# A change to a kernel

A Trainium2 kernel in raw Bass. Each change is traced through the code before it is run; then its result is given, and at the end why.

## The inputs

From the reference program:

~~~python
kernel_name = 'mk_xattn_ffn_d1_seqx_r8_4ef74f'
~~~

The reference program's inputs, by name, type and shape:

~~~text
x: float32 [32, 128, 128]
ctx_1024: float32 [32, 128, 128]
mask_BxS2_bf1: bool [32, 128]
L0_xattn_Wq: float32 [128, 128]
L0_xattn_Wkv: float32 [256, 128]
L0_xattn_Wc: float32 [128, 128]
L0_ffn_router_w: float32 [8, 128]
L0_ffn_w1: float32 [8, 512, 128]
L0_ffn_b1: float32 [8, 512]
L0_ffn_w2: float32 [8, 128, 512]
L0_ffn_b2: float32 [8, 128]
~~~

## The kernel

This version passes the check below. Parts that the changes do not touch are left out, as marked.

~~~python
import math
from contextlib import ExitStack
import concourse.bass as bass
from concourse import mybir
F32 = mybir.dt.float32
BF16 = mybir.dt.bfloat16
U8 = mybir.dt.uint8
I32 = mybir.dt.int32
U32 = mybir.dt.uint32
ALU = mybir.AluOpType
ACT = mybir.ActivationFunctionType
AX = mybir.AxisListType
P = 128
BATCH, SEQ, D = 32, 128, 128
HEADS = 16
HD = D // HEADS
PAIRS = HEADS // 2
GB = 4
GROUPS = BATCH // GB
GT = GB * SEQ
EPS = 1e-5
EXPERTS, FF = 8, 512
FC = FF // P
HALF = P // 2
SLOT = 2 * HD
SIDE_ROW = 6 * SLOT
SHIFT_ROW = SIDE_ROW + 3
ROWS = SIDE_ROW + 6
Q_PARTS = (0, 0, 1, 1, 0, 2)
K_PARTS = (0, 1, 0, 1, 2, 0)
SLOTS = 8
SIDE = 6
PART_DMAS = len(Q_PARTS)
UNITS = HEADS // 4
LAG = 3
LAST_SLOT = BATCH + LAG + 1
ROUND = BATCH // GB
# ... lines 38 to 44 stand in the diff
REGION = TOKENS + P
ROW = D + 2
TILES = TOKENS * TOPK // P + EXPERTS - 1
FIRST_ROUNDS = 6
FIRST_BATCHES = FIRST_ROUNDS * GB
FIRST = FIRST_BATCHES * SEQ * TOPK // P - EXPERTS
REST = TILES - FIRST
OLD_TILES = FIRST + EXPERTS + 7
FIRST_GROUPS = FIRST_BATCHES // GB
FOUND_AT = OLD_TILES + 3
TRING = 12
WRING = 6
AHEAD = 2
BULK = 8
PADS_AT = 24
LAST_SENDS_AT = 8
DROPPED = 2 * TOKENS + 1
VW = 16
WIDE = D + EXPERTS
XT_AT = GB + 1
PROJ = P
GAP_STEP = 13
PICKED_STEP = 12
RANKS_STEP = 14
# ... lines 69 to 73 left out
def bf16_parts(value):
    import numpy as np
    rest, parts = np.float32(value), []
    for _ in range(3):
# ... lines 78 to 82 left out
def xattn_ffn(nc, x, ctx_t, mask, mask_t, wq_t, wkv_t, wc_t, router_t, w1_t, b1, w2_t, b2, out):
    stack = ExitStack()
    with stack:
# ... lines 86 to 92 left out
        xs = xw[:, :, 0:D]
        logits = xw[:, :, D:WIDE]
        x_t = sb("x_t", [P, GT])
        mask_rows8 = sb("mask_rows8", [GROUPS, GT], U8)
        mask_rows = sb("mask_rows", [GROUPS, GT], BF16)
# ... lines 98 to 136 left out
        key_terms, query_terms = (t[0:GROUPS, :].bitcast(BF16)[:, 0:SLOTS * GT].rearrange("g (s t) -> g s t", s=SLOTS)
# ... lines 138 to 152 left out
        place_i = sb("place_i", [P, TOPK, BATCH], I32)
# ... lines 154 to 156 left out
        before = sb("before", [P, P], BF16)
        ones_b = sb("ones_b", [P, P], BF16)
        rows_out = [sb(f"rows_out{i}", [P, GB, TOPK, ROW]) for i in range(RR)]
        masked, tmp8 = ([sb(f"{name}{i}", [P, GB, EXPERTS]) for i in range(RR)] for name in ("masked", "tmp8"))
        chosen = [sb(f"chosen{i}", [P, TOPK, GB, EXPERTS]) for i in range(RR)]
        top = [[sb(f"top{k}_{i}", [P, GB]) for i in range(RR)] for k in range(TOPK)]
        index, gap, scaled_gap, ratio = ([sb(f"{name}{i}", [P, GB]) for i in range(RR)] for name in ("index", "gap", "scaled_gap", "ratio"))
        row_f = [sb(f"row_f{i}", [P, TOPK, GB]) for i in range(RR)]
        row_i = [sb(f"row_i{i}", [P, TOPK, GB], U32) for i in range(RR)]
        picked = sb("picked", [P, BATCH, EXPERTS], BF16)
        round_sum = sb("round_sum", [P, EXPERTS])
        carry = sb("carry", [P, ROUND + 1, EXPERTS], BF16)
# ... lines 169 to 180 left out
        found = [take(BATCH * D).rearrange("p (b d) -> p b d", b=BATCH) for _ in range(TOPK)]
        assert 2 * BATCH * D == 4 * SW
        xg = [take(ROW) for _ in range(TRING)]
        lone = carve(take(2 * TOKENS // P + FIRST + 2 * TILES + 8 * EXPERTS + 2 * EXPERTS * (TOKENS // P) + 12 * EXPERTS + 1
                          + 2 * max(FIRST * EXPERTS, REST * 2 * EXPERTS) + 2 * FIRST)[0:1])
        tile_lim, tile_no = lone(2 * TOKENS // P), lone(FIRST)
        expert_of, start_of = (lone(TILES).bitcast(I32) for _ in range(2))
        count, done, earlier, ceil_new = (lone(EXPERTS) for _ in range(4))
        floor_ceil = lone(2 * EXPERTS).rearrange("p (e k) -> p e k", k=2)
        ends = [lone(2 * EXPERTS) for _ in range(2)]
# ... lines 191 to 194 left out
        passed, passed2 = (lone(max(FIRST * EXPERTS, REST * 2 * EXPERTS)) for _ in range(2))
# ... lines 196 to 209 left out
        first_total_ps, total_ps = feed[:, GT - EXPERTS:GT], tail[:, GT - EXPERTS:GT]
# ... lines 211 to 215 left out
        key_terms_d = nc.dram_tensor("key_terms_d", [GROUPS, 2, SLOTS, GT], BF16, kind="Internal").ap()
        query_terms_d = nc.dram_tensor("query_terms_d", [GROUPS, 2, SLOTS, GT], BF16, kind="Internal").ap()
        mask_d = nc.dram_tensor("mask_d", [GROUPS, GT], BF16, kind="Internal").ap()
        dispatch_d = nc.dram_tensor("dispatch_d", [EXPERTS * REGION + P, ROW], F32, kind="Internal").ap()
        result_d = nc.dram_tensor("result_d", [TOPK * TOKENS, D], F32, kind="Internal").ap()
# ... lines 221 to 246 left out
        ranks_set = sem("ranks_set")
# ... lines 248 to 265 left out
        q_split = sem("q_split")
# ... lines 267 to 269 left out
        v_copied = sem("v_copied")
# ... lines 271 to 298 left out
        carried = sem("carried")
        offset_made = sem("offset_made")
        ranks_done = sem("ranks_done")
        total_done = sem("total_done")
# ... lines 303 to 307 left out
        table_steps = sem("table_steps")
# ... lines 309 to 321 left out
        found_loaded = [sem(f"found_loaded{i}") for i in range(GROUPS)]
        found_added = sem("found_added")
        out_stored = sem("out_stored")
        assert EXPERTS == GROUPS
# ... lines 326 to 334 left out
        def routed(eng, r, n):
            eng.wait_ge(route_steps[r % RR], ROUTE_STEPS * (r // RR) + n)
        def batches(r):
            return slice(GB * r, GB * (r + 1))
        def rows_gone(eng, r):
            eng.wait_ge(rows_sent[r % RR], 16 * TOPK * GB * (r // RR + 1))
        def feeding(s, lag):
            g, off = divmod(s + lag, GB)
            return g if off == 0 and 2 <= g < GROUPS else None
        def turning(s):
            g, off = divmod(s - XT_AT, GB)
            return g if off == 0 and 0 <= g < GROUPS else None
        def routing(s, lag):
            r, off = divmod(s - ROUTE_AT - lag, GB)
            return r if off == 0 and 0 <= r < ROUND - 1 else None
# ... lines 350 to 355 left out
        def table_values(engine, row, t, high):
            return nc.values_load_multi_w_load_instructions(row[0:1, t:min(t + BULK, FIRST if t < FIRST else TILES)], engines=(engine,),
                                                            min_val=0, max_val=high,
                                                            skip_runtime_bounds_check_because="counts of at most TOKENS rows bound it")[1]
        found_d = result_d.rearrange("(k p b) d -> k p b d", k=TOPK, b=BATCH)
        block = stack.enter_context(nc.Block())
        @block.sync
        def _(sp):
            sp.dma_start(xs[:, 0:GB, :], x[:, 0:GB, :]).then_inc(x_loaded[0], 16)
# ... lines 365 to 378 left out
            def load_part(g, part, side):
# ... lines 380 to 382 left out
                else:
                    sp.wait_ge(q_split, 4 * g + (1, 3, 4)[part])
# ... lines 385 to 393 left out
            sp.dma_start(xs[:, GB:2 * GB, :], x[:, GB:2 * GB, :]).then_inc(x_loaded[1], 16)
# ... lines 395 to 406 left out
            sp.dma_start(xs[:, 2 * GB:4 * GB, :], x[:, 2 * GB:4 * GB, :]).then_inc(x_loaded[2], 16)
# ... lines 408 to 417 left out
            sp.dma_start(xs[:, 4 * GB:, :], x[:, 4 * GB:, :]).then_inc(x_loaded[3], 16)
# ... lines 419 to 460 left out
            sp.wait_ge(table_steps, FIRST_STEPS)
# ... lines 462 to 466 left out
            for r in range(FIRST_ROUNDS - RR, FIRST_ROUNDS):
                rows_gone(sp, r)
            for t in range(TILES):
                if t == PADS_AT:
                    sp.wait_ge(table_steps, PADS_STEP)
# ... lines 472 to 476 left out
                if t == FIRST:
                    sp.wait_ge(table_steps, TABLE_STEPS)
# ... lines 479 to 488 left out
            def store_out(g):
                part = slice(GB * g, GB * (g + 1))
                sp.wait_ge(found_added, 2 * (g + 1))
                sp.dma_start(out[:, part, :], xs[:, part, :]).then_inc(out_stored, 16)
            for g in range(FIRST_GROUPS - 1):
                store_out(g)
            for r in range(TRING):
                sp.wait_ge(y_sent[r], 16 * ((TILES - 1 - r) // TRING + 1))
            for g in range(FIRST_GROUPS, GROUPS):
                part = slice(GB * g, GB * (g + 1))
                for k in range(TOPK):
                    sp.dma_start(found[k][:, part, :], found_d[k, :, part, :]).then_inc(found_loaded[g], 16)
            for g in range(FIRST_GROUPS - 1, GROUPS):
                store_out(g)
            sp.wait_ge(out_stored, 16 * GROUPS)
        @block.gpsimd
        def _(pool):
# ... lines 506 to 533 left out
            def scale_rows(g):
# ... lines 535 to 539 left out
                nc.gpsimd.tensor_tensor(xq[:], xs[:, part, :], scale, ALU.mult).then_inc(xq_ready, 1)
# ... lines 541 to 559 left out
            split_low(0, qrest, qpart, q_split)
# ... lines 561 to 566 left out
            split_low(1, qrest, qpart, q_split)
# ... lines 568 to 570 left out
            def constants():
                nc.gpsimd.iota(iota_i[:], [[1, EXPERTS]], base=EXPERTS, channel_multiplier=0).then_inc(iotas_made, 1)
                nc.gpsimd.iota(place_i[:], [[TOKENS, TOPK], [1, BATCH]], base=0, channel_multiplier=BATCH).then_inc(iotas_made, 1)
# ... lines 574 to 576 left out
                nc.gpsimd.memset(ones_b[:], 1.0).then_inc(ranks_set, 1)
                nc.gpsimd.memset(before[:], 1.0).then_inc(before_set, 1)
                pool.wait_ge(before_set, 1)
                nc.gpsimd.affine_select(out=before[:], in_=before[:], compare_op=ALU.is_gt, fill=0.0, base=0,
                                        pattern=[[1, P]], channel_multiplier=-1).then_inc(ranks_set, 1)
# ... lines 582 to 590 left out
            def place_rows(r):
                if r >= RR:
                    rows_gone(pool, r - RR)
                for k in range(TOPK):
# ... lines 595 to 599 left out
            def scale_gap(r):
                routed(pool, r, GAP_STEP)
# ... lines 602 to 606 left out
            def send_ready(r):
                routed(pool, r, ROUTE_STEPS)
                pool.wait_ge(rows_placed, TOPK * (r + 1))
                pool.wait_ge(rows_normed, GB * (r + 1))
                pool.wait_ge(rows_copied, r + 1)
            def send_row(r, n):
                k, b = divmod(n, GB)
# ... lines 614 to 616 left out
            def pace(s, u):
                if s < BATCH:
                    pool.wait_ge(max_taken, UNITS * s + u)
                elif s - LAG < BATCH:
# ... lines 621 to 627 left out
            for s in range(LAST_SLOT + 1):
# ... lines 629 to 642 left out
                g = feeding(s, 5)
                if g is not None:
                    split_low(g, krest, kpart, k_split)
                g = feeding(s, 3)
                if g is not None:
                    split_low(g, qrest, qpart, q_split)
                r = routing(s, 1)
                if r is not None:
                    row_scale(r)
                r = routing(s, 2)
                if r is not None:
                    place_rows(r)
                r = routing(s, 3)
                if r is not None:
                    scale_gap(r)
                    if r >= FIRST_ROUNDS:
                        share_ratio(r)
                n = 0
                for lag, count in SENDS.items():
                    r = routing(s, 3 + lag)
                    if r is not None and r < FIRST_ROUNDS - 1:
                        for _ in range(count):
                            n += 1
# ... lines 666 to 673 stand in the diff
                    copy_rows(r)
            for _ in range(TOPK * GB):
                send_next(FIRST_ROUNDS)
            row_scale(ROUND - 1)
            place_rows(ROUND - 1)
            scale_gap(ROUND - 1)
            share_ratio(ROUND - 1)
            def between(t):
                n, off = divmod(t - LAST_SENDS_AT, 3)
                if off == 0 and 0 <= n < TOPK * GB:
                    send_next(ROUND - 1)
            def store_tile(t, r, first=False):
                if not first:
                    pool.wait_ge(wait_taken, t)
                pool.wait_ge(y_gated, t + 1)
                nc.gpsimd.tensor_tensor(wait_taker[:], zero[:], zero[:], ALU.add).then_inc(wait_taken, 1)
                nc.gpsimd.indirect_dma_start(
                    out=result_d, out_offset=bass.IndirectOffsetOnAxis(ap=xg[r][:, D + 1:D + 2].bitcast(U32), axis=0),
                    in_=y_out[r][:], in_offset=None, bounds_check=TOPK * TOKENS - 1,
                    oob_is_err=False).then_inc(y_sent[r], 16)
            for t in range(TILES):
                store_tile(t, t % TRING, t == 0)
                between(t)
            assert all(sent[r] == TOPK * GB for r in range(ROUND))
        @block.scalar
        def _(act):
# ... lines 700 to 716 left out
            def split_q(g, bank):
# ... lines 718 to 720 left out
                nc.scalar.activation(qpart[0][:], bank[:], ACT.Copy).then_inc(q_split, 1)
            def split_q_rest(g):
                act.wait_ge(q_split, 4 * g + 2)
                nc.scalar.activation(qpart[1][:], qrest[:], ACT.Copy).then_inc(q_split, 1)
            def copy_v(g):
# ... lines 726 to 729 left out
                nc.scalar.activation(values_at[g % 2][:, :, :, 0:HD],
                                     feed[:].rearrange("p (x h d) -> p x h d", h=2, d=HD), ACT.Copy).then_inc(v_copied, 1)
# ... lines 732 to 738 left out
            def copy_xt(g):
                act.wait_ge(xt_turned, g + 1)
                if g:
                    act.wait_ge(proj_done, GB * g)
                nc.scalar.activation(x_t[:], heads[:], ACT.Copy).then_inc(xt_copied, 1)
# ... lines 744 to 763 left out
            def norm_row(r, b):
# ... lines 765 to 769 left out
                nc.scalar.activation(rows_out[r % RR][:, b, 0, 0:D], xs[:, n, :], ACT.Identity, bias=offset[:, n:n + 1],
# ... lines 771 to 782 left out
            split_k_rest(0)
            split_q(0, prep)
            split_q_rest(0)
            copy_xqt(1, heads)
            split_k(1, tail)
            split_k_rest(1)
            split_q(1, heads)
            split_q_rest(1)
            for s in range(LAST_SLOT + 1):
                e, a, p = s - LAG, s - LAG - 1, s - LAG - 2
                if 0 <= e < BATCH:
                    exp(e, 0)
                g = feeding(s, 6)
                if g is not None:
                    split_k(g, feed)
                g = feeding(s, 5)
                if g is not None:
                    copy_xqt(g, feed)
                g = feeding(s, 4)
                if g is not None:
                    split_q_rest(g)
                r = routing(s, 3)
                if r is not None:
# ... lines 806 to 813 stand in the diff
                    copy_shift(s - 1, p if p >= 0 else None)
                if 0 <= p < BATCH:
                    copy_yt(p)
                if s == 2:
                    act.wait_ge(router_centred, 1)
                    nc.scalar.activation(y_t[:], heads[:, 0:D], ACT.Copy).then_inc(router_set, 1)
                    nc.scalar.activation(ident_wide[:, D:WIDE], heads[:, D:WIDE], ACT.Copy).then_inc(router_set, 1)
                if s == 3:
                    act.wait_ge(router_through, 1)
# ... lines 823 to 828 stand in the diff
                g = feeding(s, 5)
                if g is not None:
                    split_q(g, feed)
                if s % GB == 1 and s // GB < GROUPS:
                    copy_v(s // GB)
                r = routing(s, 3)
                if r is not None and r < FIRST_ROUNDS:
                    share_ratio(r)
                if 0 <= e < BATCH:
                    exp(e, 3)
                if 0 <= p < BATCH:
                    residual(p)
                r = routing(s, 1)
                if r is not None:
                    norm_row(r, 0)
                r = routing(s, 2)
                if r is not None:
                    norm_row(r, 1)
                    norm_row(r, 2)
            def copy_xg(t, i):
                act.wait_ge(xg_turned, t + 1)
                nc.scalar.activation(xg_t[i], xg_ps[i], ACT.Copy).then_inc(xg_copied, 1)
            def gelu(t, i):
# ... lines 852 to 856 left out
            def load_found(t):
                g, k = divmod(t - FOUND_AT, TOPK)
# ... lines 859 to 862 left out
                act.dma_start(found[k][:, part, :], found_d[k, :, part, :]).then_inc(found_loaded[g], 16)
            copy_xg(0, 0)
            for t in range(TILES):
                if t + 1 < TILES:
# ... lines 867 to 872 left out
                if FOUND_AT <= t < FOUND_AT + TOPK * FIRST_GROUPS:
                    load_found(t)
            gate_y(TILES - 1, (TILES - 1) % 2, (TILES - 1) % TRING)
        @block.tensor
        def _(pe):
# ... lines 878 to 927 left out
            def attend(n):
                pe.wait_ge(exp_done, UNITS * (n + 1))
                pe.wait_ge(v_copied, n // GB + 1)
# ... lines 931 to 940 left out
            def turn_x(g, n):
                pe.wait_ge(y_ready, n)
                for b in range(GB):
                    last = nc.tensor.transpose(heads[:, b * SEQ:(b + 1) * SEQ], xs[:, GB * g + b, :], ident)
                last.then_inc(xt_turned, 1)
# ... lines 946 to 963 left out
            def rank(r):
                routed(pe, r, PICKED_STEP)
                if r:
                    pe.wait_ge(carried, r)
                nc.tensor.matmul(rank_ps[r], before[:], picked[:, batches(r), :].rearrange("p b e -> p (b e)"), start=True, stop=False)
                for j in range(1, GB):
                    own = picked[:, GB * r:GB * (r + 1) - j, :].rearrange("p b e -> p (b e)")
                    nc.tensor.matmul(rank_ps[r][:, j * EXPERTS:], ones_b[:], own, start=False, stop=False)
                nc.tensor.matmul(rank_ps[r], ones_b[:],
                                 carry[:, r, :].rearrange("p (o e) -> p o e", o=1).to_broadcast([P, GB, EXPERTS]),
                                 start=False, stop=True).then_inc(ranks_done, 1)
            def centre_router():
                pe.wait_ge(out_weights_loaded, 16)
                pe.wait_ge(q_split, 6)
                nc.tensor.transpose(heads[:, 0:D], wc_sb, ident)
                pe.wait_ge(router_loaded, 16)
                nc.tensor.matmul(heads[:, D:WIDE], centre[:], router_sb[:], start=True, stop=True).then_inc(router_centred, 1)
            def route_outputs():
                pe.wait_ge(router_set, 2)
                nc.tensor.matmul(heads[:, 0:EXPERTS], y_t[:], ident_wide[:, D:WIDE], start=True, stop=True).then_inc(router_through, 1)
            pe.wait_ge(ident_made, 3)
            pe.wait_ge(q_weights_loaded, 16)
            nc.tensor.matmul(heads[:, 0:D], centre[:], wq_sb[:], start=True, stop=True).then_inc(wq_centred, 1)
            pe.wait_ge(kv_loaded, 16)
            project_k(0, feed)
            turn_xq(0, prep)
            pe.wait_ge(wq_copied, 1)
            project_q(0, prep)
            project_k(1, tail)
            turn_xq(1, heads)
            project_q(1, heads)
            for s in range(LAST_SLOT + 1):
                m, e = s if s < BATCH else None, s - LAG if 0 <= s - LAG < BATCH else None
                a, p = s - LAG - 1, s - LAG - 2
                if m is not None and m % GB == 0:
                    stack_ready(pe, m // GB)
# ... lines 1000 to 1007 stand in the diff
                    project_k(g, feed)
                g = feeding(s, 5)
                if g is not None:
# ... lines 1011 to 1026 stand in the diff
                    attend(a)
                if 0 < s <= BATCH:
                    if s == 1:
                        pe.wait_ge(q_split, 2)
                    turn_shift(s - 1, p if p >= 0 else None)
# ... lines 1032 to 1037 stand in the diff
                if s % GB == 1 and s // GB < GROUPS:
                    g = s // GB
                    pe.wait_ge(q_split, 4 * min(g + 1, GROUPS - 1) + 2)
                    if g == 0:
                        pe.wait_ge(k_split, 2)
# ... lines 1043 to 1052 stand in the diff
                    route_outputs()
                scores(m, e, 3)
                if 0 <= a < BATCH:
                    if a == 0:
                        pe.wait_ge(wide_set, 1)
                    if turning(s) is not None:
                        pe.wait_ge(xt_copied, turning(s) + 1)
                    turn_heads(a)
                if 0 <= p < BATCH:
                    project_y(p)
            def turn_tile(t, i, r, first=False):
                pe.wait_ge(xg_loaded[r], ring_count(t, r))
                if not first:
                    pe.wait_ge(xg_copied, t)
                nc.tensor.transpose(xg_ps[i], xg[r][:, 0:D], ident[:]).then_inc(xg_turned, 1)
            def up(t, i):
                pe.wait_ge(w1_loaded[t % WRING], 16 * (t // WRING + 1))
                pe.wait_ge(xg_copied, t + 1)
                if t >= 2:
                    pe.wait_ge(bias_added, t - 1)
                for c in range(FC):
                    last = nc.tensor.matmul(up_ps[i][:, c * P:(c + 1) * P], w1_ring[t % WRING][:, c * P:(c + 1) * P],
                                            xg_t[i], start=True, stop=True)
# ... lines 1076 to 1085 left out
            def between(t):
                if t == 1:
                    rank(ROUND - 1)
                if t == 4:
                    pe.wait_ge(carried, ROUND)
                    routed(pe, ROUND - 1, RANKS_STEP)
                    nc.tensor.matmul(total_ps, ones_b[:], carry[:, ROUND, :], start=True, stop=True).then_inc(total_done, 1)
            pe.wait_ge(resid_done, BATCH)
            pe.wait_ge(table_steps, FIRST_STEPS)
# ... lines 1095 to 1097 left out
            for t in range(TILES):
                up(t, t % 2)
                if t + 1 < TILES:
# ... lines 1101 to 1103 left out
                if t == FIRST:
                    pe.wait_ge(table_steps, TABLE_STEPS)
# ... lines 1106 to 1108 left out
            down(TILES - 1, (TILES - 1) % 2, experts[in_bulk(TILES - 1)])
        @block.vector
        def _(dve):
# ... lines 1112 to 1116 left out
            def row_stats(first, end):
                for n in range(first, end):
                    nc.vector.bn_stats(stats[:, n, :], xs[:, n, :]).then_inc(ln_stats, 1)
            def row_moments(part):
# ... lines 1121 to 1123 left out
                nc.vector.tensor_tensor(moment_sum[:, at], stats[:, at, 2], stats[:, at, 5], ALU.add).then_inc(ln_moments, 1)
# ... lines 1125 to 1127 left out
                nc.vector.tensor_scalar(moment_sum[:, at], moment_sum[:, at], 1.0 / D, EPS,
                                        ALU.mult, ALU.add).then_inc(ln_moments, 1)
                dve.wait_ge(ln_moments, 4 * part + 4)
                nc.vector.tensor_tensor(var_eps[:, at], moment_sum[:, at], diff_sq[:, at], ALU.add).then_inc(ln_var, 1)
# ... lines 1132 to 1152 left out
            def row_stats2(n):
                dve.wait_ge(resid_done, n + 1)
                nc.vector.bn_stats(stats2[:, n, :], xs[:, n, :]).then_inc(ln2_stats, 1)
# ... lines 1156 to 1158 left out
            def row_var2(r):
# ... lines 1160 to 1162 left out
                nc.vector.tensor_scalar(var_eps2[:, at], moments2[:, at, 1], EPS, None, ALU.add).then_inc(ln2_var, 1)
# ... lines 1164 to 1167 left out
            def top_of(r, k):
                i, src = r % RR, (logits[:, batches(r), :], masked[r % RR][:])[k]
                if k:
                    routed(dve, r, 6)
# ... lines 1172 to 1174 left out
            def mark_equal(r, k):
                i, src = r % RR, (logits[:, batches(r), :], masked[r % RR][:])[k]
                routed(dve, r, (1, 7)[k])
                nc.vector.tensor_tensor(tmp8[i][:], src, wide(top[k], r), ALU.is_equal).then_inc(route_steps[i], 1)
            def mark_number(r, k):
                i = r % RR
                routed(dve, r, (2, 8)[k])
                nc.vector.scalar_tensor_tensor(out=tmp8[i][:], in0=tmp8[i][:], scalar=-float(EXPERTS), in1=ids(),
                                               op0=ALU.mult, op1=ALU.add).then_inc(route_steps[i], 1)
            def first_number(r, k):
                i = r % RR
                routed(dve, r, (3, 9)[k])
                nc.vector.tensor_reduce(index[i][:], tmp8[i][:], AX.X, ALU.min).then_inc(route_steps[i], 1)
            def choose(r, k):
                i = r % RR
                routed(dve, r, (4, 10)[k])
                nc.vector.scalar_tensor_tensor(out=chosen[i][:, k], in0=ids(), scalar=-float(EXPERTS), in1=wide(index, r),
                                               op0=ALU.add, op1=ALU.is_equal).then_inc(route_steps[i], 1)
            def mask_first(r):
                i = r % RR
                routed(dve, r, 5)
                nc.vector.scalar_tensor_tensor(out=masked[i][:], in0=chosen[i][:, 0], scalar=-3.0e38, in1=logits[:, batches(r), :],
                                               op0=ALU.mult, op1=ALU.add).then_inc(route_steps[i], 1)
            def pick(r):
                routed(dve, r, PICKED_STEP - 1)
                nc.vector.tensor_tensor(picked[:, batches(r), :], chosen[r % RR][:, 0], chosen[r % RR][:, 1],
                                        ALU.add).then_inc(route_steps[r % RR], 1)
            def top_gap(r):
                routed(dve, r, 7)
                nc.vector.tensor_tensor(gap[r % RR][:], top[1][r % RR][:], top[0][r % RR][:], ALU.subtract).then_inc(route_steps[r % RR], 1)
            def sum_round(r):
                routed(dve, r, PICKED_STEP)
                nc.vector.tensor_reduce(round_sum[:], picked[:, batches(r), :].rearrange("p b e -> p e b"), AX.X,
                                        ALU.add).then_inc(summed, 1)
            def carry_on(r):
                dve.wait_ge(summed, r + 1)
                if r:
                    dve.wait_ge(carried, r)
                nc.vector.tensor_tensor(carry[:, r + 1, :], carry[:, r, :], round_sum[:], ALU.add).then_inc(carried, 1)
            def row_ranks(r):
                i = r % RR
                dve.wait_ge(ranks_done, r + 1)
                nc.vector.tensor_tensor(tmp8[i][:], rank_ps[r].rearrange("p (b e) -> p b e", b=GB),
                                        first_row[:].rearrange("p (o e) -> p o e", o=1).to_broadcast([P, GB, EXPERTS]),
                                        ALU.add).then_inc(route_steps[i], 1)
            def row_terms(r):
                i = r % RR
                routed(dve, r, RANKS_STEP)
                both = chosen[i][:].rearrange("p k b e -> p k (b e)")
                ranks = tmp8[i][:].rearrange("p (o b) e -> p o (b e)", o=1).to_broadcast([P, TOPK, GB * EXPERTS])
                nc.vector.tensor_tensor(both, both, ranks, ALU.mult).then_inc(route_steps[i], 1)
            def row_numbers(r):
                i = r % RR
                routed(dve, r, RANKS_STEP + 1)
                nc.vector.tensor_reduce(row_f[i][:].rearrange("p k b -> p (k b)"), chosen[i][:].rearrange("p k b e -> p (k b) e"), AX.X,
                                        ALU.add).then_inc(route_steps[i], 1)
            def row_indices(r):
                i = r % RR
                routed(dve, r, RANKS_STEP + 2)
                nc.vector.tensor_copy(row_i[i][:], row_f[i][:]).then_inc(route_steps[i], 1)
            def share_sum(r):
                i = r % RR
                dve.wait_ge(ratio_done, r + 1)
                nc.vector.tensor_scalar(index[i][:], ratio[i][:], 1.0, None, ALU.add).then_inc(route_steps[i], 1)
            def share_first(r):
# ... lines 1240 to 1242 left out
                routed(dve, r, ROUTE_STEPS - 2)
                nc.vector.reciprocal(rows_out[i][:, :, 0, D], index[i][:]).then_inc(route_steps[i], 1)
            def share_second(r):
                i = r % RR
                routed(dve, r, ROUTE_STEPS - 1)
# ... lines 1248 to 1264 left out
            for s in range(3):
                step(nc.vector.tensor_scalar(key_terms[:, 2 * s + 1, :], mask_rows[:], -neg[s], neg[s], ALU.mult, ALU.add))
# ... lines 1267 to 1273 left out
            split_rest(0, prep, qrest, qpart, q_split)
# ... lines 1275 to 1281 left out
            def link(ins):
                table[0] += 1
                ins.then_inc(table_steps, 1)
                dve.wait_ge(table_steps, table[0])
# ... lines 1286 to 1293 left out
            def hop(n, by, width):
                a, b = ends[n % 2], ends[(n + 1) % 2]
                link(nc.vector.tensor_copy(b[:, 0:by], a[:, 0:by]))
                link(nc.vector.tensor_tensor(b[:, by:width], a[:, by:width], a[:, 0:width - by], ALU.add))
            def table_first(part):
                whole = floor_ceil[:, :, 1]
                if part == 0:
                    dve.wait_ge(total_done, 1)
                    link(nc.vector.tensor_copy(count, first_total_ps[0:1, :]))
                    link(nc.vector.tensor_tensor(over.rearrange("p e k j -> p e (k j)"), spread(count, 2 * TOKENS // P),
                                                 by_tile(tile_lim, EXPERTS), ALU.is_gt))
                    link(nc.vector.tensor_reduce(floor_ceil, over, AX.X, ALU.add))
                    link(nc.vector.tensor_copy(ends[0][:, 0:EXPERTS], whole))
                    hop(0, 1, EXPERTS)
                if part == 1:
                    hop(1, 2, EXPERTS)
                    hop(2, 4, EXPERTS)
                    link(nc.vector.tensor_tensor(earlier, ends[1][:, 0:EXPERTS], whole, ALU.subtract))
                    link(nc.vector.tensor_scalar(earlier, earlier, -1.0, float(FIRST), ALU.mult, ALU.add))
                    link(nc.vector.scalar_tensor_tensor(out=done, in0=earlier, scalar=0.0, in1=whole, op0=ALU.max, op1=ALU.min))
                if part == 2:
                    link(nc.vector.tensor_scalar(steps_at[:, 0:EXPERTS], whole, -float(P), float(REGION), ALU.mult, ALU.add))
                    link(nc.vector.tensor_tensor(first(passed), spread(tile_no, EXPERTS), by_tile(ends[1][:, 0:EXPERTS], FIRST), ALU.is_ge))
                    link(nc.vector.tensor_reduce(expert_f, first(passed), AX.X, ALU.add))
                    link(nc.vector.tensor_copy(expert_of[:, 0:FIRST], expert_f))
                    link(nc.vector.tensor_tensor(first(passed2), first(passed), by_tile(steps_at[:, 0:EXPERTS], FIRST), ALU.mult))
                    link(nc.vector.tensor_reduce(start_f, first(passed2), AX.X, ALU.add))
                    link(nc.vector.scalar_tensor_tensor(out=start_of[:, 0:FIRST], in0=tile_no, scalar=float(P), in1=start_f,
                                                        op0=ALU.mult, op1=ALU.add))
                    assert table[0] == FIRST_STEPS, table[0]
            for s in range(LAST_SLOT + 1):
# ... lines 1325 to 1327 left out
                if s == 0:
                    split_rest(1, heads, qrest, qpart, q_split)
                if s == 5:
# ... lines 1331 to 1333 left out
                    const(nc.vector.memset(carry[:, 0, :], 0.0))
# ... lines 1335 to 1337 left out
                r = routing(s, 4)
                late = r is not None and r < FIRST_ROUNDS - 1
                if late:
                    row_indices(r)
                r = routing(s, 2)
                if r is not None:
                    mark_number(r, 1)
                r = routing(s, 1)
# ... lines 1346 to 1348 left out
                if g is not None:
                    split_rest(g, feed, qrest, qpart, q_split)
                if 0 <= p - 1 < BATCH:
                    row_stats2(p - 1)
                r = routing(s, 0)
                if r is not None:
                    top_of(r, 0)
                r = routing(s, 2)
# ... lines 1357 to 1360 left out
                if late:
                    share_sum(routing(s, 4))
                r = routing(s, 0)
                if r is not None:
                    mark_equal(r, 0)
                r = routing(s, 1)
                if r is not None:
                    mask_first(r)
                r = routing(s, 2)
                if r is not None:
                    choose(r, 1)
                g = feeding(s, 6)
                if g is not None:
                    split_rest(g, feed, krest, kpart, k_split)
                if 0 <= p - 1 < BATCH:
                    row_moments2(p - 1)
                r = routing(s, 1)
                if r is not None:
                    top_of(r, 1)
                if m < BATCH:
                    take_max(m, 2)
                if late:
                    share_first(routing(s, 4))
                r = routing(s, 0)
                if r is not None:
                    mark_number(r, 0)
                    row_var2(r)
                r = routing(s, 1)
                if r is not None:
                    mark_equal(r, 1)
                r = routing(s, 2)
# ... lines 1392 to 1400 stand in the diff
                    share_second(routing(s, 4))
                r = routing(s, 0)
                if r is not None:
                    first_number(r, 0)
                r = routing(s, 2)
                if r is not None:
# ... lines 1407 to 1415 stand in the diff
                r = routing(s, 3)
                if r is not None:
                    row_numbers(r)
                if r is not None and r >= FIRST_ROUNDS - 1:
                    row_indices(r)
# ... lines 1421 to 1432 stand in the diff
                    row_moments(2)
                if s in (1, 2, 3, 4):
                    if s == 1:
                        dve.wait_ge(x_loaded[3], 16)
                    row_stats(GB * (s + 3), GB * (s + 4))
                    if s == 4:
                        row_moments(3)
            def route_last(r):
                row_stats2(BATCH - 1)
                top_of(r, 0)
                row_moments2(BATCH - 1)
                mark_equal(r, 0)
                row_var2(r)
                mark_number(r, 0)
                first_number(r, 0)
                choose(r, 0)
                mask_first(r)
                top_of(r, 1)
                mark_equal(r, 1)
                mark_number(r, 1)
                first_number(r, 1)
                choose(r, 1)
                pick(r)
# ... lines 1456 to 1458 left out
            def between(t):
# ... lines 1460 to 1462 left out
                if t == 2:
                    row_ranks(r)
                    row_terms(r)
# ... lines 1466 to 1474 left out
            def norm_rows(r):
                dve.wait_ge(offset_made, r + 1)
                rows_gone(dve, r - RR)
                for b in range(GB):
                    n = GB * r + b
                    nc.vector.tensor_scalar(rows_out[r % RR][:, b, 0, 0:D], xs[:, n, :], rstd2[:, n:n + 1], offset[:, n:n + 1],
                                            ALU.mult, ALU.add).then_inc(rows_normed, 1)
            def table_second(part):
                if part == 0:
                    dve.wait_ge(total_done, 2)
                    link(nc.vector.tensor_tensor(last_row[:], total_ps, first_row[:], ALU.add))
# ... lines 1486 to 1488 left out
                if part == 1:
# ... lines 1490 to 1492 left out
                    link(nc.vector.tensor_reduce(ceil_new, over[:, :, 0, :], AX.X, ALU.add))
                    link(nc.vector.tensor_tensor(tiles_of[:, 0:EXPERTS], floor_ceil[:, :, 0], done, ALU.subtract))
                if part == 2:
                    link(nc.vector.tensor_tensor(tiles_of[:, EXPERTS:], ceil_new, floor_ceil[:, :, 0], ALU.subtract))
                    link(nc.vector.scalar_tensor_tensor(out=first_at[:, 0:EXPERTS], in0=done, scalar=float(P), in1=first_row[0:1, :],
                                                        op0=ALU.mult, op1=ALU.add))
                    link(nc.vector.scalar_tensor_tensor(out=first_at[:, EXPERTS:2 * EXPERTS], in0=floor_ceil[:, :, 0], scalar=float(P),
                                                        in1=first_row[0:1, :], op0=ALU.mult, op1=ALU.add))
# ... lines 1501 to 1503 left out
                    hop(0, 1, 2 * EXPERTS)
                if part == 4:
                    hop(1, 2, 2 * EXPERTS)
                    hop(2, 4, 2 * EXPERTS)
                if part == 5:
                    hop(3, 8, 2 * EXPERTS)
                    link(nc.vector.tensor_tensor(steps_at, first_at[:, 1:], first_at[:, 0:2 * EXPERTS], ALU.subtract))
                if part == 6:
                    link(nc.vector.scalar_tensor_tensor(out=steps_at, in0=tiles_of, scalar=-float(P), in1=steps_at,
                                                        op0=ALU.mult, op1=ALU.add))
                    link(nc.vector.tensor_tensor(rest(passed), spread(tile_no[:, 0:REST], 2 * EXPERTS), by_tile(ends[0], REST), ALU.is_ge))
                if part == 7:
                    link(nc.vector.tensor_reduce(expert_f[:, 0:REST], rest(passed), AX.X, ALU.add))
                    link(nc.vector.tensor_tensor(rest(passed2), rest(passed), by_tile(steps_at, REST), ALU.mult))
                    link(nc.vector.tensor_reduce(start_f[:, 0:REST], rest(passed2), AX.X, ALU.add))
                if part == 8:
                    link(nc.vector.scalar_tensor_tensor(out=start_f[:, 0:REST], in0=tile_no[:, 0:REST], scalar=float(P), in1=start_f[:, 0:REST],
                                                        op0=ALU.mult, op1=ALU.add))
                    link(nc.vector.tensor_scalar(start_of[:, FIRST:], start_f[:, 0:REST], first_at[:, 0:1], float(EXPERTS * REGION),
                                                 ALU.add, ALU.min))
                    link(nc.vector.tensor_scalar(start_f[:, 0:REST], expert_f[:, 0:REST], float(EXPERTS), float(EXPERTS), ALU.is_ge, ALU.mult))
                if part == 9:
# ... lines 1526 to 1538 stand in the diff
                    dve.wait_ge(gelu_done, t - 1)
                bias = b1_cols[:, bass.ds(e * FC, FC)].rearrange("p (c o) -> p c o", o=1).to_broadcast([P, FC, P])
                nc.vector.tensor_tensor(biased[i].rearrange("p (c t) -> p c t", c=FC),
                                        up_ps[i].rearrange("p (c t) -> p c t", c=FC), bias, ALU.add).then_inc(bias_added, 1)
            def sum_y(t, i, e):
                dve.wait_ge(down_done, t + 1)
                if t >= 2:
                    dve.wait_ge(y_gated, t - 1)
                nc.vector.tensor_tensor(y_sum[i], down_ps[i], b2_sb[:, bass.ds(e * D, D)], ALU.add).then_inc(y_summed, 1)
            route_last(ROUND - 1)
            dve.wait_ge(bias_loaded, 32)
            experts = table_values(mybir.EngineType.DVE, expert_of, 0, EXPERTS - 1)
            for t in range(TILES):
                before_e = experts[in_bulk(t - 1)] if t else None
                if t and bulk_at(t):
                    experts = table_values(mybir.EngineType.DVE, expert_of, t, EXPERTS - 1)
                add_bias(t, t % 2, experts[in_bulk(t)])
# ... lines 1556 to 1567 stand in the diff
    import concourse.bacc as bacc
    from concourse import mybir as mb
    from concourse.bass_utils import run_bass_kernel_spmd
    def lay(a):
        return np.ascontiguousarray(a)
    def pair_columns(w_t):
        return w_t.reshape(D, PAIRS, 2, HD).transpose(0, 2, 3, 1).reshape(D, D)
    x, ctx = np.asarray(x), np.asarray(ctx_1024)
    mask = np.asarray(mask_BxS2_bf1).view(np.uint8)
    wkv_t = np.asarray(L0_xattn_Wkv).T
    arrays = {
        "x": lay(x.transpose(1, 0, 2)),
        "ctx_t": lay(ctx.transpose(2, 0, 1).reshape(D, BATCH * SEQ)),
        "mask": lay(mask.reshape(GROUPS, GT)),
        "mask_t": lay(mask.T),
        "wq_t": lay(pair_columns(np.asarray(L0_xattn_Wq).T)),
        "wkv_t": lay(np.concatenate([pair_columns(wkv_t[:, :D]), wkv_t[:, D:]], axis=1)),
        "wc_t": lay(np.asarray(L0_xattn_Wc).T),
        "router_t": lay(np.asarray(L0_ffn_router_w).T),
        "w1_t": lay(np.asarray(L0_ffn_w1).transpose(2, 0, 1)),
        "b1": lay(np.asarray(L0_ffn_b1).reshape(1, EXPERTS * FF)),
        "w2_t": lay(np.asarray(L0_ffn_w2).reshape(EXPERTS, D, FC, P).transpose(3, 0, 2, 1)),
        "b2": lay(np.asarray(L0_ffn_b2).reshape(1, EXPERTS * D)),
# ... lines 1591 to 1598 left out
~~~

## The check

Each version is built for the chip and then run in the instruction-level simulator with its race detector on. The run must end, and the outputs must be finite and agree with the reference within bounds. A version can fail by a data race, a semaphore race, a deadlock, NaN or inf, wrong values, a read of memory that it has not written, or a refusal by the build. The simulator fills memory that was never written with NaN and refuses most reads of bytes that still belong to an earlier tile.

## Change 1, to the kernel above

~~~diff
--- before.py
+++ after.py
@@ -38,7 +38,6 @@
 RR = 3
 ROUTE_AT = 2 * GB + 1
 SENDS = {1: 1, 2: 2, 3: 3, 4: 2}
-SENDS_LAST = {0: 3, 1: 3, 2: 2}
 RING = 3
 TOKENS = BATCH * SEQ
 TOPK = 2
@@ -666,8 +665,8 @@
                             if n > 1:
                                 pace(s, n)
                             send_next(r)
-                if s - LAST_SLOT + len(SENDS_LAST) > 0:
-                    for _ in range(SENDS_LAST[s - LAST_SLOT + len(SENDS_LAST) - 1]):
+                if routing(s, 4) == FIRST_ROUNDS - 1:
+                    for _ in range(TOPK * GB):
                         send_next(FIRST_ROUNDS - 1)
                 r = routing(s, 3)
                 if r is not None:
@@ -806,8 +805,6 @@
                     norm_row(r, 3)
                 if 0 <= e < BATCH:
                     exp(e, 1)
-                if turning(s) is not None:
-                    copy_xt(turning(s))
                 if 0 <= a < BATCH:
                     copy_attn(a)
                 if 0 < s <= BATCH:
@@ -823,6 +820,8 @@
                     nc.scalar.activation(wc_wide[:, D:WIDE], heads[:, 0:EXPERTS], ACT.Copy).then_inc(wide_set, 1)
                 if 0 <= e < BATCH:
                     exp(e, 2)
+                if turning(s) is not None:
+                    copy_xt(turning(s))
                 g = feeding(s, 6)
                 if g is not None:
                     split_k_rest(g)
@@ -1000,8 +999,6 @@
                 if e is not None:
                     pe.wait_ge(shift_loaded[e % 2], 16 * (e // 2 + 1))
                 scores(m, e, 0)
-                if turning(s) is not None:
-                    turn_x(turning(s), min(a, BATCH))
                 g = feeding(s, 6)
                 if g is not None:
                     pe.wait_ge(v_copied, g - 1)
@@ -1011,16 +1008,6 @@
                     pe.wait_ge(k_split, 4 * g + 2)
                     turn_xq(g, feed)
                 scores(m, e, 1)
-                r = routing(s, 3)
-                if r is not None:
-                    if r == 0:
-                        pe.wait_ge(ranks_set, 2)
-                    pe.wait_ge(q_split, 4 * min(r + 4, GROUPS - 1) + 2)
-                    if r == FIRST_ROUNDS:
-                        pe.wait_ge(table_steps, 1)
-                    elif r == FIRST_ROUNDS - 1:
-                        pe.wait_ge(v_copied, GROUPS)
-                    rank(r)
                 if 0 <= a < BATCH:
                     if a == 0:
                         pe.wait_ge(k_split, 6)
@@ -1032,6 +1019,8 @@
                 if 0 <= p < BATCH:
                     turn_y(p)
                 scores(m, e, 2)
+                if turning(s) is not None:
+                    turn_x(turning(s), min(a, BATCH))
                 g = feeding(s, 5)
                 if g is not None:
                     project_q(g, feed)
@@ -1043,10 +1032,19 @@
                     if g >= 3:
                         routed(pe, g - 3, RANKS_STEP)
                     project_v(g)
-                if s == ROUTE_AT + GB * FIRST_ROUNDS:
-                    pe.wait_ge(carried, FIRST_ROUNDS)
-                    routed(pe, FIRST_ROUNDS - 1, RANKS_STEP)
-                    nc.tensor.matmul(first_total_ps, ones_b[:], carry[:, FIRST_ROUNDS, :], start=True, stop=True).then_inc(total_done, 1)
+                r = routing(s, 3)
+                if r is not None:
+                    if r == 0:
+                        pe.wait_ge(ranks_set, 2)
+                    pe.wait_ge(q_split, 4 * min(r + 4, GROUPS - 1) + 2)
+                    if r == FIRST_ROUNDS:
+                        routed(pe, r - 1, RANKS_STEP)
+                        pe.wait_ge(table_steps, 1)
+                    elif r == FIRST_ROUNDS - 1:
+                        pe.wait_ge(v_copied, GROUPS)
+                        pe.wait_ge(carried, FIRST_ROUNDS)
+                        nc.tensor.matmul(first_total_ps, ones_b[:], carry[:, FIRST_ROUNDS, :], start=True, stop=True).then_inc(total_done, 1)
+                    rank(r)
                 if s == 2:
                     centre_router()
                 if s == 3:
@@ -1392,9 +1390,6 @@
                 if r is not None:
                     pick(r)
                     top_gap(r)
-                r = routing(s, 3)
-                if r is not None:
-                    row_ranks(r)
                 if m < BATCH:
                     take_max(m, 3)
                 if late:
@@ -1407,9 +1402,11 @@
                     sum_round(r)
                 r = routing(s, 3)
                 if r is not None:
-                    row_terms(r)
+                    row_ranks(r)
                 if 0 <= a < BATCH:
                     normalise(a)
+                if r is not None:
+                    row_terms(r)
                 r = routing(s, 2)
                 if r is not None:
                     carry_on(r)
@@ -1421,12 +1418,12 @@
                     share_sum(r)
                     share_first(r)
                     share_second(r)
-                if s == LAST_SLOT - 4:
+                if s == LAST_SLOT - 5:
                     dve.wait_ge(sexp_done, UNITS * FIRST_BATCHES)
                     const(nc.vector.tensor_copy(tile_lim, tile_lim_i[:]))
                     const(nc.vector.tensor_copy(tile_no, tile_no_i[:]))
-                if LAST_SLOT - 3 <= s < LAST_SLOT:
-                    table_first(s - LAST_SLOT + 3)
+                if LAST_SLOT - 4 <= s < LAST_SLOT - 1:
+                    table_first(s - LAST_SLOT + 4)
                 if s == 0:
                     dve.wait_ge(x_loaded[2], 16)
                     row_stats(2 * GB, 4 * GB)
@@ -1526,13 +1523,12 @@
                     link(nc.vector.tensor_tensor(expert_f[:, 0:REST], expert_f[:, 0:REST], start_f[:, 0:REST], ALU.subtract))
                     link(nc.vector.tensor_scalar(expert_of[:, FIRST:], expert_f[:, 0:REST], float(EXPERTS - 1), None, ALU.min))
                     assert table[0] == TABLE_STEPS, table[0]
-            def add_found(g):
+            def add_found(g, k):
                 part = slice(GB * g, GB * (g + 1))
                 dve.wait_ge(found_loaded[g], 32)
-                for k in range(TOPK):
-                    nc.vector.tensor_tensor(xs[:, part, :], xs[:, part, :], found[k][:, part, :], ALU.add).then_inc(found_added, 1)
-                    if not k:
-                        dve.wait_ge(found_added, 2 * g + 1)
+                if k:
+                    dve.wait_ge(found_added, 2 * g + 1)
+                nc.vector.tensor_tensor(xs[:, part, :], xs[:, part, :], found[k][:, part, :], ALU.add).then_inc(found_added, 1)
             def add_bias(t, i, e):
                 dve.wait_ge(up_done, t + 1)
                 if t >= 2:
@@ -1556,12 +1552,13 @@
                 if t:
                     sum_y(t - 1, (t - 1) % 2, before_e)
                 between(t)
-                g, off = divmod(t - FOUND_AT - 2 * TOPK, TOPK)
-                if off == 0 and 0 <= g < FIRST_GROUPS - 1:
-                    add_found(g)
+                g, k = divmod(t - FOUND_AT - 2 * TOPK, TOPK)
+                if 0 <= g < FIRST_GROUPS - 1:
+                    add_found(g, k)
             sum_y(TILES - 1, (TILES - 1) % 2, experts[in_bulk(TILES - 1)])
             for g in range(FIRST_GROUPS - 1, GROUPS):
-                add_found(g)
+                for k in range(TOPK):
+                    add_found(g, k)
 def kernel(x, ctx_1024, mask_BxS2_bf1, L0_xattn_Wq, L0_xattn_Wkv, L0_xattn_Wc, L0_ffn_router_w, L0_ffn_w1, L0_ffn_b1,
            L0_ffn_w2, L0_ffn_b2):
     import numpy as np
~~~

### Trace

1. The diff, hunk by hunk.
 - Constants: `SENDS_LAST` goes.
 - Pool: the eight sends of round 5 move to the slot where `routing(s, 4) == 5` (`rows_sent[2]`).
 - ACT: `copy_xt` moves behind `exp(e, 2)` (`heads`, `x_t`, `xt_copied`).
 - PE: `turn_x` moves behind `scores(m, e, 2)`, `rank` moves behind `project_v`, and the `first_total_ps` matmul moves ahead of `rank(5)` (`feed` bank, `total_done`).
 - DVE: `row_ranks` moves behind `sum_round`, and `row_terms` behind `normalise`.
 - DVE: the `tile_lim` and `tile_no` copies and `table_first` move one slot earlier (`table_steps`).
 - DVE: `add_found(g)` becomes `add_found(g, k)`, one addition per tile (`xs`, `found`, `found_added`).

2. Sizes. `LAST_SLOT` = 32 + 3 + 1 = 36. `routing(s, lag)` gives r where s = 9 + lag + 4r, for r 0 to 6. TOKENS = 4096, TOPK = 2, EXPERTS = 8. TILES = 64 + 7 = 71. FIRST = 24·128·2/128 − 8 = 40. `OLD_TILES` = 40 + 8 + 7 = 55 and `FOUND_AT` = 58. `FIRST_GROUPS` = 6.

3. Do the sends of round 5 happen exactly eight times, on finished rows? `routing(s, 4) == 5` holds only at s = 33, giving TOPK·GB = 8 sends, which agrees with the later assert on `sent`. `SENDS` excludes round 5 through `r < FIRST_ROUNDS - 1`. `send_ready` waits for `routed(pool, r, ROUTE_STEPS)`, `rows_placed`, `rows_normed` and `rows_copied`. Pool runs `scale_gap(5)` and `copy_rows(5)` at s = 32, so none of these needs a later Pool instruction. Closed by those waits.

4. Can `turn_x` and `copy_xt` block each other or race on `heads`? `turning(s)` is non-None at s = 5, 9, ..., 33. At s = 5, PE waits `y_ready` >= 1, transposes four blocks, and raises `xt_turned` to 1. ACT has `copy_attn`, `copy_shift`, `copy_yt` and `exp(e, 2)` ahead of its copy, and their PE producers all stand ahead of `turn_x` now. ACT then waits `xt_turned` >= 1 and, for g > 0, `proj_done` >= 4g, which belongs to earlier slots. PE next touches `heads` at `turn_heads(a)`, behind `pe.wait_ge(xt_copied, turning(s) + 1)`. The bodies of `attend` and `turn_y` are partly left out, so their banks cannot be read. No cycle shows, because every ACT predecessor has its producer in front.

5. Does the total collide with `rank(5)` in the `feed` bank? At s = 32, PE waits `v_copied` >= 8 and `carried` >= 6 (`carry_on(5)` runs at s = 31), then writes the total and issues `rank(5)`. The first matmul of `rank(5)` has `start=True`. The Trainium skill on PSUM says that this clears written-bits of the bank, not data, so the finished total stays readable. DVE reads the total in `table_first(0)` at the end of s = 32, after `row_ranks(5)` has waited `ranks_done` >= 6, so PE is no longer writing there. `rank(6)` at s = 36 waits `routed(pe, 5, RANKS_STEP)` and `table_steps` >= 1, which covers both reads. The columns of `rank_ps` are left out; an overlap with the last 8 columns cannot be judged. On the printed lines, the order is covered.

6. Can `row_ranks` deadlock in its later place? DVE now runs `take_max(m, 3)` first, whose scores PE issues after `rank(r)`. `rank(r)` needs `PICKED_STEP`, raised one slot earlier, and `carried` >= r, also earlier. So PE gets through to `scores(m, e, 3)`. `row_terms` still waits `RANKS_STEP`, and r is not reassigned between the two. No cycle.

7. Is the earlier table safe? The copies at s = 31 keep `dve.wait_ge(sexp_done, UNITS * FIRST_BATCHES)` = 96, for batches up to 23, whose exponentials ACT issues by s = 26. Parts 0, 1 and 2 run at s = 32, 33 and 34, so `FIRST_STEPS` is still reached in the same order. SP's lines right after its `FIRST_STEPS` wait are left out, but `rows_gone` for rounds 3 to 5 is kept.

8. Does the split `add_found` execute every pair? In the tile loop, `g, k = divmod(t - FOUND_AT - 2 * TOPK, TOPK)` is divmod(t − 62, 2).
 - t = 61 gives (−1, 1), rejected.
 - t = 62 gives (0, 0), t = 63 gives (0, 1). With g = 0, k = 1 the wait is `found_added` >= 1, met by the k = 0 addition.
 - t = 66 gives (2, 0) and t = 67 gives (2, 1).
 - t = 69 gives (3, 1), after which `found_added` reaches 8.
 - t = 70 gives (4, 0), which raises it to 9.
 - (4, 1) needs t = 71, and `for t in range(TILES)` ends at t = 70.

9. Does anything after the loop supply (4, 1)? The tail is `for g in range(FIRST_GROUPS - 1, GROUPS)`, starting at g = 5. The old code did both additions of group 4 at t = 70, since off was 0 there; the new one does only k = 0. No other printed line calls `add_found`.

10. What follows on DVE? After the loop, `found_added` = 9. `add_found(5, 0)` waits `found_loaded[5]` >= 32, and both of its loads can arrive: ACT's `load_found` runs for t = 58 to 69, covering g = 0 to 5. The addition raises `found_added` to 10. `add_found(5, 1)` then executes `dve.wait_ge(found_added, 2 * g + 1)`, which asks for 11. The next increment is the addition behind that same wait, on the same engine. Nothing else increments `found_added` in the printed lines. The wait is never met.

11. Could another symptom come first? SP's `store_out(4)` waits `found_added` >= 10, met by the addition of group 5, so it stores group 4 without its second expert. That is a wrong value in `out`, but its write of group 4 has no later DVE writer to race with. SP then waits for 12 at `store_out(5)` and also stops. The run does not end, so outputs are never compared.

12. Weighing. The moves of steps 3 to 7 show no break on the printed lines. The missing (4, 1) is certain on every schedule, because it follows from TILES = 71 and the start at t = 62. DVE should stop at `found_added` >= 11 with the count at 10, and SP should stay behind it. The forecast is a hang.

Verdict before the run: it deadlocks (chance of passing: 2 in 100).

### Result

The version deadlocked.

~~~text
DeadlockException: Deadlock detected!
simulate(): machine quiescent with 7 timeline(s) still parked — deadlock:
  Core 0: DVE waits for an instruction of its own.
  Core 0: DVE is stuck at I-12469 (TensorTensor, kernel.py:1531): found_added (Sem246) is 10 and must be >= 11. DVE I-12469 (TensorTensor, kernel.py:1531) would add 1, but DVE is stuck at it; 4 more instructions would add to it.
  Core 0: PE is stuck at I-12488 (EventSemaphore, just after kernel.py:1080): barrier_Pool_Activation_PE_DVE_SP_release (Sem97) is 0 and must be >= 1. PL I-12495 (EventSemaphore) would add 4, but comes 1 instruction after I-12494, where PL is stuck.
  Core 0: PL is stuck at I-12494 (EventSemaphore, just after kernel.py:689): barrier_Pool_Activation_PE_DVE_SP_gather (Sem96) is 2 and must be >= 4. SP I-12491 (Drain, just after kernel.py:491) would add 1, but comes 4 instructions after I-1570, where SP is stuck; 1 more instruction would add to it.
  Core 0: ACT is stuck at I-12486 (EventSemaphore, just after kernel.py:855): barrier_Pool_Activation_PE_DVE_SP_release (Sem97) is 0 and must be >= 1. PL I-12495 (EventSemaphore) would add 4, but comes 1 instruction after I-12494, where PL is stuck.
  Core 0: SP is stuck at I-1570 (DMACopy, kernel.py:491): found_added (Sem246) is 10 and must be >= 12. DVE I-12469 (TensorTensor, kernel.py:1531) would add 1, but DVE is stuck at it; 4 more instructions would add to it.
~~~

## Trying a fix

Steps 8 to 10 found this fault. The message's DVE line, `found_added` at 10 and needed at 11, is `add_found(5, 1)` missing the increment of (4, 1). SP's wait for 12 at `store_out(5)` follows from it. The repair must issue (4, 1) once, before group 5.

~~~diff
--- before.py
+++ after.py
@@ -1557,4 +1557,5 @@
                     add_found(g, k)
             sum_y(TILES - 1, (TILES - 1) % 2, experts[in_bulk(TILES - 1)])
+            add_found(FIRST_GROUPS - 2, TOPK - 1)
             for g in range(FIRST_GROUPS - 1, GROUPS):
                 for k in range(TOPK):
~~~

`add_found(4, 1)` now finds `found_added` at 9 and raises it to 10, so `store_out(4)` sees both experts. Groups 5 to 7 add six more, giving 16, which meets SP's last wait. The loop keeps one addition per tile. Both loads of group 4 are issued by t = 67. The remaining risk is a wrong value from the `feed` bank or `heads` moves, since some of those lines are left out and the deadlocked run compared no outputs. Chance of passing: 88 in 100.

The patched version passed the check.

The run confirms that the missing pair was the fault and reports no second one behind it. It tests the moves of the change only together, so it proves none alone, and the patched version was not run on a chip. The count of 16 meets SP's last wait on `found_added`, in `store_out(7)`; SP's last wait of all is on `out_stored`. The patch cures the fault and brings no waits but the two that `add_found` makes for every such pair. (4, 1) now follows the last `sum_y`. The tail call names one pair, so it fits only where `TILES` and `FOUND_AT` leave exactly (4, 1) over.

## Why change 1 failed

The rule comes from the code: every pair (g, k) must be added exactly once for `xs` to be right, and `dve.wait_ge(found_added, 2 * g + 1)` needs as many increments as there are pairs before (g, 1), so a missing pair leaves it short. Before the change, `if off == 0` handed a whole group to `add_found(g)`, so a loop that ended on the first tile of a pair left nothing over.

A chip would hang too, since no instruction can supply the missing increment; the Trainium skill on debugging hangs names unsatisfiable semaphore waits as a cause.

The trace in hindsight. Steps 8 to 10 decided it, and they hold.

Steps 4 and 5 rested partly on left-out lines, among them the banks of `attend` and `turn_y` and the columns of `rank_ps`. In step 7 the increment of `sexp_done` is also not printed, so "for batches up to 23" rests partly on the semaphore's name. The patched version keeps those moves, and its run reported no race or deadlock in them. Step 11's incomplete store of group 4 follows from the same missing pair, and the patched version adds both halves first.

To carry over. When a loop step that did a whole group is split into one step per part, list the last pair the loop reaches and the first pair the tail issues. An odd number of remaining trips can strand half a group. A counted wait behind it may then never fill, or may be met by a later group's increment before its own data is complete, as in `store_out(4)`.
